# A change to a kernel

A Trainium2 kernel in raw Bass. Each change is traced through the code before it is run; then its result is given, and at the end why.

## The inputs

The reference program's inputs, by name, type and shape:

~~~text
dense_ctx: float32 [2048, 16]
ids: int32 [2048, 40]
tbl_0: float32 [125000, 64]
tbl_1: float32 [1000, 64]
tbl_2: float32 [12500, 64]
tbl_3: float32 [1000, 64]
tbl_4: float32 [125000, 64]
tbl_5: float32 [1250, 64]
tbl_6: float32 [125000, 64]
tbl_7: float32 [1250, 64]
tbl_8: float32 [1000, 64]
tbl_9: float32 [1000, 64]
tbl_10: float32 [1000, 64]
tbl_11: float32 [1000, 64]
tbl_12: float32 [1000, 64]
tbl_13: float32 [1000, 64]
tbl_14: float32 [1000, 64]
tbl_15: float32 [1250, 64]
tbl_16: float32 [1250, 64]
tbl_17: float32 [12500, 64]
tbl_18: float32 [1000, 64]
tbl_19: float32 [1000, 64]
tbl_20: float32 [1250, 64]
tbl_21: float32 [1000, 64]
tbl_22: float32 [1000, 64]
tbl_23: float32 [1250, 64]
tbl_24: float32 [12500, 64]
tbl_25: float32 [12500, 64]
tbl_26: float32 [12500, 64]
tbl_27: float32 [1250, 64]
tbl_28: float32 [1000, 64]
tbl_29: float32 [1000, 64]
tbl_30: float32 [12500, 64]
tbl_31: float32 [1250, 64]
tbl_32: float32 [12500, 64]
tbl_33: float32 [1250, 64]
tbl_34: float32 [1250, 64]
tbl_35: float32 [1250, 64]
tbl_36: float32 [1250, 64]
tbl_37: float32 [1250, 64]
tbl_38: float32 [1250, 64]
tbl_39: float32 [1250, 64]
W_top1: float32 [796, 512]
b_top1: float32 [512]
W_top2: float32 [512, 256]
b_top2: float32 [256]
W_top3: float32 [256, 1]
L0_rec_W: float32 [780, 64, 64]
~~~

## The kernel

This version passes the check below.

~~~python
import concourse.bass as bass
from concourse import mybir
from contextlib import ExitStack
BATCH, FIELDS, DIM = 2048, 40, 64
PAIRS = FIELDS * (FIELDS - 1) // 2
DENSE, H1, H2 = 16, 512, 256
VOCAB = [125000, 1000, 12500, 1000, 125000, 1250, 125000, 1250, 1000, 1000, 1000, 1000, 1000, 1000, 1000,
         1250, 1250, 12500, 1000, 1000, 1250, 1000, 1000, 1250, 12500, 12500, 12500, 1250, 1000, 1000,
         12500, 1250, 12500, 1250, 1250, 1250, 1250, 1250, 1250, 1250]
P = 128
CB = 512
CHUNKS = BATCH // CB
SUB = CB // P
T = FIELDS // 2
def step_list(blocks):
    steps, visits = [], []
    for lo, hi in blocks:
        for k in range(hi):
            first = len(steps)
            if k % 2 and k > lo:
                steps.append((len(visits), k - 1, None))
                visits[-1][2] = first
            steps += [(len(visits), k, t) for t in range(max(lo, k + 1), hi)]
            visits.append([k, first, len(steps) - 1])
    return steps, visits
N = T * T // 2
ZSTEPS = 32
ZG = -(-N // ZSTEPS)
DENSE_ROW = 96
LASTK = DENSE_ROW + DENSE
WS = 5
WSLOTS = N // WS
WRING = 4
RAWRING = 2
WCOLS = 2 * P
XRING = 4
GRING = 4
PRING = 4
UBUF = 3
TSTEPS = T // 2
LAG = 2
M1, M2 = H1 // P, H2 // P
TOP_GROUPS = M1 + M2 + 1
TOP_AT = 2
BATCHES = N // 2
def z_place(n, h):
    g = n // ZSTEPS
    s = 2 * (n - g * ZSTEPS) + h
    ways = 3 if g == ZG - 1 else 4
    return g, s % ways, s // ways
def pair(i, j):
    return i * FIELDS - i * (i + 1) // 2 + (j - i - 1)
TOPS = ([(1, m, q, q == ZG - 1) for m in range(M1) for q in range(ZG)] +
        [(2, m, q, q == M1 - 1) for m in range(M2) for q in range(M1)] +
        [(3, 0, q, q == M2 - 1) for q in range(M2)])
class Plan:
    def __init__(self, first, prefetch):
        self.first = first
        self.steps, self.visits = step_list([(0, 4), (4, 8), (8, 12), (12, T)] if first else [(0, T)])
        assert len(self.steps) == N and len(self.visits) % XRING == 0
        where = {s[1:]: n for n, s in enumerate(step_list([(0, T)])[0])}
        self.image = [where[s[1:]] for s in self.steps]
        out = []
        tops = [] if first else list(TOPS)
        own = 0
        staged = 0 if first else 2
        split = 0
        later = []
        ahead = [84 + 12 * i if first else 12 + 19 * i for i in range(TSTEPS)]
        def need(t):
            nonlocal own
            while first and own <= t // 2:
                out.append(("transpose", 0, own))
                own += 1
        for n, (v, k, t) in enumerate(self.steps):
            need(k + 1 if t is None else t)
            while later and later[0][0] <= n:
                out.append(later.pop(0)[1])
            while staged < len(self.visits) and self.visits[max(staged - 2, 0)][1] <= n and (
                    not first or self.visits[staged][0] // 2 < own):
                out.append(("stage", 0, staged))
                later.append((n if staged <= v + 1 else n + 2, ("spread", 0, staged)))
                staged += 1
            while later and later[0][0] <= n:
                out.append(later.pop(0)[1])
            while first and split < WSLOTS and (split - WRING + 1) * WS <= n:
                out.append(("split", split))
                split += 1
            if n >= TOP_AT and tops:
                out.append(("top", tops.pop(0)))
            out.append(("pairs", n))
            if prefetch and n in ahead:
                out.append(("transpose", 1, ahead.index(n)))
            if n % 2 and n >= LAG + 1:
                out.append(("sum", (n - 1 - LAG) // 2))
        assert staged == len(self.visits) and not later
        out += [("sum", j) for j in range((N - LAG) // 2, BATCHES)]
        if prefetch:
            out += [("stage", 1, 0), ("stage", 1, 1), ("spread", 1, 0), ("spread", 1, 1)]
        out.append(("last z",))
        self.order = out
        uses = [o for o in out if o[0] in ("pairs", "transpose")]
        self.buffer = {o: i % UBUF for i, o in enumerate(uses)}
        self.before = {o: uses[i - UBUF] if i >= UBUF else None for i, o in enumerate(uses)}
    def z_rows(self):
        out = []
        for n, (_, k, t) in enumerate(self.steps):
            for h in (0, 1):
                g, c, q = z_place(n, h)
                row = g * P + 32 * c + 2 * q
                if t is None:
                    out.append((row + 1, pair(2 * (k + h), 2 * (k + h) + 1)))
                else:
                    out += [(row + e, pair(2 * k + h, 2 * t + e)) for e in (0, 1)]
        return out
FIRST, MIDDLE, LAST = Plan(True, True), Plan(False, True), Plan(False, False)
def visits_before(c):
    if isinstance(c, int) and c == 0:
        return 0
    return len(FIRST.visits) + (c - 1) * T
def pair_tower(nc, ids, tables, w_pairs, dense, w1_first, w1_rest, b1, w2, b2, w3, y):
    f32, f32r = mybir.dt.float32, mybir.dt.float32r
    i32, u32 = mybir.dt.int32, mybir.dt.uint32
    ALU = mybir.AluOpType
    ACT = mybir.ActivationFunctionType
    ctx = ExitStack()
    with ctx:
        def sb(name, shape, dt=f32):
            return ctx.enter_context(nc.sbuf_tensor(name, shape, dt))
        def sem(name):
            return ctx.enter_context(nc.semaphore(name))
        w_split = nc.dram_tensor("w_split", (P, N * WCOLS), f32, kind="Internal").ap()
        weights = sb("weights", [P, WRING, WS * WCOLS], f32r)
        staged = sb("staged", [P, XRING, 2, 2, CB], f32r)
        index = sb("index", [P, CHUNKS * SUB * FIELDS], i32)
        index_now = sb("index_now", [P, SUB * FIELDS], i32)
        gathered = sb("gathered", [P, GRING, SUB, 2 * DIM])
        emb = sb("emb", [P, 2 * T, CB])
        prod = sb("prod", [P, PRING, 2, CB])
        z = sb("z", [P, ZG, CB])
        hidden = sb("hidden", [P, (M1 + M2) * CB])
        h1 = hidden[:, 0:M1 * CB].rearrange("p (m n) -> p m n", m=M1)
        h2 = hidden[:, M1 * CB:(M1 + M2) * CB].rearrange("p (m n) -> p m n", m=M2)
        raw = hidden[:, 0:RAWRING * WS * WCOLS].rearrange("p (r n) -> p r n", r=RAWRING)
        ysb = sb("ysb", [1, CB])
        w1s = sb("w1s", [P, ZG, H1])
        w2s = sb("w2s", [P, M1, H2])
        w3s = sb("w3s", [P, M2])
        b1s = sb("b1s", [P, M1])
        b2s = sb("b2s", [P, M2])
        ident = sb("ident", [P, P])
        band = sb("band", [P, 62])
        u = ctx.enter_context(nc.psum_tensor("u", [P, UBUF, 2, CB], f32))
        zacc = ctx.enter_context(nc.psum_tensor("zacc", [P, CB], f32))
        tacc = ctx.enter_context(nc.psum_tensor("tacc", [P, CB], f32))
        index_loaded = sem("index_loaded")
        index_copied = sem("index_copied")
        small_loaded = sem("small_loaded")
        w1_loaded = sem("w1_loaded")
        dense_loaded = sem("dense_loaded")
        ident_made = sem("ident_made")
        band_made = sem("band_made")
        raw_loaded = [sem(f"raw_loaded{i}") for i in range(RAWRING)]
        high_ready = sem("high_ready")
        split_ready = sem("split_ready")
        w_stored = [sem(f"w_stored{i}") for i in range(WRING)]
        w_loaded = [sem(f"w_loaded{i}") for i in range(WRING)]
        rows_gathered = [sem(f"rows_gathered{i}") for i in range(GRING)]
        rows_transposed = sem("rows_transposed")
        emb_ready = sem("emb_ready")
        x_high = sem("x_high")
        x_low = sem("x_low")
        staged_ready = sem("staged_ready")
        u_ready = sem("u_ready")
        prod_ready = sem("prod_ready")
        sums_done = sem("sums_done")
        z_copied = sem("z_copied")
        top_ready = sem("top_ready")
        top_copied = sem("top_copied")
        out_stored = sem("out_stored")
        block = ctx.enter_context(nc.Block())
        def emb_base(c, ahead):
            if isinstance(c, int):
                return (c + ahead) % 2 * T
            return (c - 1) * T if ahead else (2 - c) * T
        def alone(engine, c):
            if not isinstance(c, int):
                engine.nop(nofuse=True)
        def chunks(engine, body):
            body(0, FIRST)
            with engine.Fori(1, CHUNKS - 1) as c:
                body(c, MIDDLE)
            body(CHUNKS - 1, LAST)
        @block.sync
        def _(sp):
            sp.dma_start(index[:, :], ids[:, :]).then_inc(index_loaded, 16)
            def load_raw(s):
                if s >= RAWRING:
                    sp.wait_ge(split_ready, s - RAWRING + 1)
                for r in range(WS):
                    at = FIRST.image[s * WS + r] * WCOLS
                    for half in (0, 1):
                        sp.dma_start(raw[half * DIM:(half + 1) * DIM, s % RAWRING, r * WCOLS:(r + 1) * WCOLS],
                                     w_pairs[:, at:at + WCOLS]).then_inc(raw_loaded[s % RAWRING], 16)
            for s in range(RAWRING):
                load_raw(s)
            sp.dma_start(w2s[:, :, :], w2).then_inc(small_loaded, 16)
            sp.dma_start(w3s[:, :], w3).then_inc(small_loaded, 16)
            sp.dma_start(b1s[:, :], b1).then_inc(small_loaded, 16)
            sp.dma_start(b2s[:, :], b2).then_inc(small_loaded, 16)
            sp.dma_start(w1s[:, :, :], w1_first).then_inc(w1_loaded, 16)
            for s in range(WSLOTS):
                sp.wait_ge(split_ready, s + 1)
                for r in range(WS):
                    at = FIRST.image[s * WS + r] * WCOLS
                    sp.dma_start(w_split[:, at:at + WCOLS], weights[:, s % WRING, r * WCOLS:(r + 1) * WCOLS].bitcast(f32)
                                 ).then_inc(w_stored[s % WRING], 16)
                if s + RAWRING < WSLOTS:
                    load_raw(s + RAWRING)
            for i in range(WRING):
                sp.wait_ge(w_stored[i], WSLOTS // WRING * WS * 16)
            def load(c):
                for s in range(WSLOTS):
                    sp.wait_ge(u_ready, c * N + (s - WRING + 1) * WS)
                    sp.dma_start(weights[:, s % WRING, :].bitcast(f32),
                                 w_split[:, s * WS * WCOLS:(s + 1) * WS * WCOLS]).then_inc(w_loaded[s % WRING], 16)
            with sp.Fori(1, CHUNKS) as c:
                load(c)
        @block.gpsimd
        def _(pool):
            pool.memset(ident[:, :], 0.0).then_inc(ident_made, 1)
            pool.wait_ge(ident_made, 1)
            pool.affine_select(out=ident[:, :], in_=ident[:, :], compare_op=ALU.not_equal, fill=1.0, base=0,
                               pattern=[[-1, P]], channel_multiplier=1).then_inc(ident_made, 1)
            pool.wait_ge(index_loaded, 16)
            def gather_chunk(c):
                if not (isinstance(c, int) and c == 0):
                    for i in range(GRING):
                        pool.wait_ge(rows_gathered[i], c * (T // GRING * 2 * SUB * 16))
                pool.tensor_copy(index_now[:, :], index[:, bass.ds(c * SUB * FIELDS, SUB * FIELDS)]
                                 ).then_inc(index_copied, 1)
                pool.wait_ge(index_copied, c + 1)
                for t in range(T):
                    if not (isinstance(c, int) and c == 0 and t < GRING):
                        pool.wait_ge(rows_transposed, c * TSTEPS + (t - GRING) // 2 + 1)
                    alone(pool, c)
                    for s in range(SUB):
                        for e in (0, 1):
                            f = 2 * t + e
                            col = s * FIELDS + f
                            pool.indirect_dma_start(
                                out=gathered[:, t % GRING, s, e * DIM:(e + 1) * DIM], out_offset=None,
                                in_=tables[f],
                                in_offset=bass.IndirectOffsetOnAxis(
                                    ap=index_now[:, col:col + 1].bitcast(u32), axis=0),
                            ).then_inc(rows_gathered[t % GRING], 16)
            gather_chunk(0)
            with pool.Fori(1, CHUNKS) as c:
                gather_chunk(c)
        def slot_is_new(c, v):
            return isinstance(c, int) and c == 0 and v < XRING
        def staged_slot_free(engine, c, v, plan):
            if v >= XRING:
                engine.wait_ge(u_ready, c * N + plan.visits[v - XRING][2] + 1)
            elif not slot_is_new(c, v):
                engine.wait_ge(u_ready, (c - 1) * N + last_use(v) + 1)
        def last_use(v):
            return max(p.visits[len(p.visits) - XRING + v][2] for p in (FIRST, MIDDLE))
        @block.scalar
        def _(act):
            def copy_emb(c, ahead, i, plan):
                act.wait_ge(rows_transposed, (c + ahead) * TSTEPS + i + 1)
                if not (isinstance(c, int) and c + ahead < 2):
                    act.wait_ge(prod_ready, (c + ahead - 1) * N)
                alone(act, c)
                nc.scalar.activation(emb[:, bass.ds(emb_base(c, ahead) + 2 * i, 2), :],
                                     u[:, plan.buffer["transpose", ahead, i], :, :], ACT.Copy).then_inc(emb_ready, 1)
            def stage(c, ahead, v, plan):
                k = MIDDLE.visits[v][0] if ahead else plan.visits[v][0]
                act.wait_ge(emb_ready, (c + ahead) * TSTEPS + k // 2 + 1)
                staged_slot_free(act, c + ahead, v, plan)
                alone(act, c)
                for e in (0, 1):
                    x = emb[e * DIM:(e + 1) * DIM, bass.ds(emb_base(c, ahead) + k, 1), :].rearrange("p o n -> p (o n)")
                    for half in (0, 1):
                        ins = nc.scalar.activation(staged[half * DIM:(half + 1) * DIM, v % XRING, e, 0, :], x,
                                                   ACT.Copy)
                ins.then_inc(x_high, 1)
            def spread(c, ahead, v):
                act.wait_ge(x_low, visits_before(c + ahead) + v + 1)
                for e in (0, 1):
                    low = staged[:, v % XRING, e, 1, :]
                    ins = nc.scalar.activation(low[(1 - e) * DIM:(2 - e) * DIM, :],
                                               low[e * DIM:(e + 1) * DIM, :].bitcast(f32), ACT.Copy)
                ins.then_inc(staged_ready, 1)
            def split_high(s):
                act.wait_ge(raw_loaded[s % RAWRING], (s // RAWRING + 1) * 2 * WS * 16)
                if s >= WRING:
                    act.wait_ge(u_ready, (s - WRING + 1) * WS)
                    act.wait_ge(w_stored[s % WRING], s // WRING * WS * 16)
                nc.scalar.activation(weights[:, s % WRING, :], raw[:, s % RAWRING, :], ACT.Copy
                                     ).then_inc(high_ready, 1)
            def copy_z(c, g):
                act.wait_ge(sums_done, c * BATCHES + min((g + 1) * ZSTEPS // 2, BATCHES))
                if g == 0 and not (isinstance(c, int) and c == 0):
                    act.wait_ge(top_ready, (c - 1) * TOP_GROUPS + M1)
                rows = DENSE_ROW if g == ZG - 1 else P
                nc.scalar.activation(z[0:rows, g, :], zacc[0:rows, :], ACT.Copy).then_inc(z_copied, 1)
                if g == 0:
                    act.dma_start(z[DENSE_ROW:LASTK, ZG - 1, :],
                                  dense[:, bass.ds(c * CB, CB)]).then_inc(dense_loaded, 16)
            def copy_top(c, item):
                layer, m, _, _ = item
                done = {1: 0, 2: M1, 3: M1 + M2}[layer] + m
                act.wait_ge(top_ready, c * TOP_GROUPS + done + 1)
                if layer == 1:
                    ins = nc.scalar.activation(h1[:, m, :], tacc[:, :], ACT.Relu, bias=b1s[:, m:m + 1])
                elif layer == 2:
                    ins = nc.scalar.activation(h2[:, m, :], tacc[:, :], ACT.Relu, bias=b2s[:, m:m + 1])
                else:
                    ins = nc.scalar.activation(ysb[0:1, :], tacc[0:1, :], ACT.Copy)
                ins.then_inc(top_copied, 1)
                if layer == 3:
                    act.wait_ge(top_copied, (c + 1) * TOP_GROUPS)
                    act.dma_start(y[:, bass.ds(c * CB, CB)], ysb[0:1, :]).then_inc(out_stored, 16)
                    act.wait_ge(out_stored, (c + 1) * 16)
            def body(c, plan):
                for o in plan.order:
                    if o[0] == "transpose":
                        copy_emb(c, o[1], o[2], plan)
                    elif o[0] == "stage":
                        stage(c, o[1], o[2], plan)
                    elif o[0] == "spread":
                        spread(c, o[1], o[2])
                    elif o[0] == "split":
                        split_high(o[1])
                    elif o[0] == "sum" and (o[1] + 1) * 2 % ZSTEPS == 0:
                        copy_z(c, (o[1] + 1) * 2 // ZSTEPS - 1)
                    elif o[0] == "last z":
                        copy_z(c, ZG - 1)
                    elif o[0] == "top" and o[1][3]:
                        copy_top(c - 1, o[1])
                        if o[1][0] == 1 and o[1][1] == M1 - 1 and plan is MIDDLE:
                            act.dma_start(w1s[:, :, :], w1_rest).then_inc(w1_loaded, 16)
            act.wait_ge(small_loaded, 4 * 16)
            chunks(act, body)
            for item in TOPS:
                if item[3]:
                    copy_top(CHUNKS - 1, item)
        @block.vector
        def _(dve):
            dve.memset(band[:, :], 0.0).then_inc(band_made, 1)
            dve.wait_ge(band_made, 1)
            dve.memset(band[0:DIM, 30:31], 1.0).then_inc(band_made, 1)
            dve.memset(band[DIM:P, 31:32], 1.0).then_inc(band_made, 1)
            def low_parts(c, ahead, v, plan):
                k = MIDDLE.visits[v][0] if ahead else plan.visits[v][0]
                dve.wait_ge(x_high, visits_before(c + ahead) + v + 1)
                alone(dve, c)
                for e in (0, 1):
                    own = slice(e * DIM, (e + 1) * DIM)
                    x = emb[own, bass.ds(emb_base(c, ahead) + k, 1), :].rearrange("p o n -> p (o n)")
                    ins = nc.vector.tensor_tensor(staged[own, v % XRING, e, 1, :], x,
                                                  staged[own, v % XRING, e, 0, :].bitcast(f32), ALU.subtract)
                ins.then_inc(x_low, 1)
            def split_low(s):
                dve.wait_ge(high_ready, s + 1)
                w = weights[DIM:P, s % WRING, :]
                nc.vector.tensor_tensor(w, raw[DIM:P, s % RAWRING, :], w.bitcast(f32), ALU.subtract
                                        ).then_inc(split_ready, 1)
            def multiply(c, n, plan):
                _, k, t = plan.steps[n]
                if plan is FIRST:
                    dve.wait_ge(emb_ready, (k + 1 if t is None else t) // 2 + 1)
                elif n == 0:
                    dve.wait_ge(emb_ready, (c + 1) * TSTEPS)
                dve.wait_ge(u_ready, c * N + n + 1)
                if not (isinstance(c, int) and c * N + n < PRING):
                    dve.wait_ge(sums_done, c * BATCHES + (n - PRING) // 2 + 1)
                alone(dve, c)
                if t is None:
                    x = emb[:, bass.ds(emb_base(c, 0) + k, 2), :]
                else:
                    x = emb[:, bass.ds(emb_base(c, 0) + t, 1), :].broadcast_to([P, 2, CB])
                nc.vector.tensor_tensor(prod[:, n % PRING, :, :], u[:, plan.buffer["pairs", n], :, :], x,
                                        ALU.mult).then_inc(prod_ready, 1)
            def body(c, plan):
                for o in plan.order:
                    if o[0] == "stage":
                        low_parts(c, o[1], o[2], plan)
                    elif o[0] == "split":
                        split_low(o[1])
                    elif o[0] == "pairs":
                        multiply(c, o[1], plan)
            chunks(dve, body)
        @block.tensor
        def _(pe):
            def transpose_step(c, ahead, i, b):
                for h in (0, 1):
                    t = 2 * i + h
                    turns = (c + ahead) * (T // GRING) + t // GRING + 1
                    pe.wait_ge(rows_gathered[t % GRING], turns * (2 * SUB * 16))
                    for s in range(SUB):
                        last = nc.tensor.transpose(u[:, b, h, s * P:(s + 1) * P],
                                                   gathered[:, t % GRING, s, :], ident[:, :])
                last.then_inc(rows_transposed, 1)
            def pair_step(c, n, plan):
                v, k, t = plan.steps[n]
                s = n // WS
                if n % WS == 0:
                    if plan is FIRST:
                        pe.wait_ge(split_ready, s + 1)
                    else:
                        pe.wait_ge(w_loaded[s % WRING], ((c - 1) * (WSLOTS // WRING) + s // WRING + 1) * 16)
                if n == plan.visits[v][1] or n == 0:
                    pe.wait_ge(staged_ready, visits_before(c) + v + 1)
                for h in (0, 1):
                    w0 = (n % WS * 2 + h) * P
                    w = weights[:, s % WRING, w0:w0 + P]
                    x = staged[:, (v if t is not None else v - 1 + h) % XRING, h if t is not None else 0, :, :]
                    for part in (0, 1):
                        last = nc.tensor.matmul(u[:, plan.buffer["pairs", n], h, :], w, x[:, part, :],
                                                start=(part == 0), stop=(part == 1))
                last.then_inc(u_ready, 1)
            def sum_step(c, j):
                pe.wait_ge(prod_ready, c * N + 2 * j + 2)
                if j % (ZSTEPS // 2) == 0 and not (isinstance(c, int) and c == 0 and j == 0):
                    pe.wait_ge(z_copied, c * ZG + j // (ZSTEPS // 2))
                for n in (2 * j, 2 * j + 1):
                    for h in (0, 1):
                        g, cg, q = z_place(n, h)
                        end = not any(z_place(s // 2, s % 2)[:2] == (g, cg) for s in range(2 * n + h + 1, 2 * N))
                        last = nc.tensor.matmul(zacc[32 * cg:32 * cg + 32, :], band[:, 30 - 2 * q:62 - 2 * q],
                                                prod[:, n % PRING, h, :], start=(q == 0), stop=end)
                last.then_inc(sums_done, 1)
            def top_step(c, item):
                layer, m, q, end = item
                if q == 0:
                    group = {1: 0, 2: M1, 3: M1 + M2}[layer] + m
                    if not (isinstance(c, int) and c == 0 and group == 0):
                        if isinstance(c, int) or group:
                            pe.wait_ge(top_copied, c * TOP_GROUPS + group)
                if layer == 1 and m == 0:
                    pe.wait_ge(z_copied, c * ZG + q + 1)
                    if q == 0:
                        pe.wait_ge(w1_loaded, (min(c, 2) + 1) * 16 if isinstance(c, int) else (c + 1) * 16)
                    if q == ZG - 1:
                        pe.wait_ge(dense_loaded, (c + 1) * 16)
                if layer == 1:
                    rows = LASTK if q == ZG - 1 else P
                    last = nc.tensor.matmul(tacc[:, :], w1s[0:rows, q, m * P:(m + 1) * P], z[0:rows, q, :],
                                            start=(q == 0), stop=end)
                elif layer == 2:
                    last = nc.tensor.matmul(tacc[:, :], w2s[:, q, m * P:(m + 1) * P], h1[:, q, :],
                                            start=(q == 0), stop=end)
                else:
                    last = nc.tensor.matmul(tacc[0:1, :], w3s[:, q:q + 1], h2[:, q, :], start=(q == 0), stop=end)
                if end:
                    last.then_inc(top_ready, 1)
            pe.wait_ge(ident_made, 2)
            pe.wait_ge(band_made, 3)
            pe.wait_ge(small_loaded, 4 * 16)
            def body(c, plan):
                begun = False
                for o in plan.order:
                    if o[0] in ("pairs", "transpose"):
                        if not begun and plan is not FIRST:
                            pe.wait_ge(emb_ready, (c + 1) * TSTEPS)
                            pe.wait_ge(prod_ready, c * N)
                        begun = True
                        if plan.before[o]:
                            if plan.before[o][0] == "pairs":
                                pe.wait_ge(prod_ready, c * N + plan.before[o][1] + 1)
                            else:
                                pe.wait_ge(emb_ready, (c + plan.before[o][1]) * TSTEPS + plan.before[o][2] + 1)
                    if o[0] == "pairs":
                        pair_step(c, o[1], plan)
                    elif o[0] == "transpose":
                        transpose_step(c, o[1], o[2], plan.buffer[o])
                    elif o[0] == "sum":
                        sum_step(c, o[1])
                    elif o[0] == "top":
                        top_step(c - 1, o[1])
            chunks(pe, body)
            for item in TOPS:
                top_step(CHUNKS - 1, item)
def kernel(**inputs):
    import numpy as np
    import concourse.bacc as bacc
    from concourse.bass_utils import run_bass_kernel_spmd
    nc = bacc.Bacc("TRN2", target_bir_lowering=False, num_devices=1)
    arrays = {}
    def given(name, a):
        a = np.ascontiguousarray(a)
        arrays[name] = a
        return nc.dram_tensor(name, a.shape, mybir.dt.from_np(a.dtype), kind="ExternalInput").ap()
    ids = np.asarray(inputs["ids"])
    ids = given("ids", ids.reshape(CHUNKS * SUB, P, FIELDS).transpose(1, 0, 2).reshape(P, -1))
    tables = [given(f"tbl_{f}", np.asarray(inputs[f"tbl_{f}"])) for f in range(FIELDS)]
    w = np.asarray(inputs["L0_rec_W"])
    w_pairs = np.zeros((DIM, N, 2, P), w.dtype)
    for n, (_, k, t) in enumerate(MIDDLE.steps):
        for h in (0, 1):
            if t is None:
                w_pairs[:, n, h, DIM:] = w[pair(2 * (k + h), 2 * (k + h) + 1)]
            else:
                for e in (0, 1):
                    w_pairs[:, n, h, e * DIM:(e + 1) * DIM] = w[pair(2 * k + h, 2 * t + e)]
    w_pairs = given("w_pairs", w_pairs.reshape(DIM, N * WCOLS))
    top1 = np.asarray(inputs["W_top1"])
    w1 = []
    for name, plan in (("w_top1_first", FIRST), ("w_top1_rest", MIDDLE)):
        rows = np.zeros((ZG * P, H1), top1.dtype)
        for row, p in plan.z_rows():
            rows[row] = top1[p]
        rows[(ZG - 1) * P + DENSE_ROW:(ZG - 1) * P + LASTK] = top1[PAIRS:]
        w1.append(given(name, rows.reshape(ZG, P, H1).transpose(1, 0, 2)))
    w2 = given("w_top2", np.asarray(inputs["W_top2"]).reshape(M1, P, H2).transpose(1, 0, 2))
    w3 = given("w_top3", np.asarray(inputs["W_top3"]).reshape(M2, P).T)
    b1 = given("b_top1", np.asarray(inputs["b_top1"]).reshape(M1, P).T)
    b2 = given("b_top2", np.asarray(inputs["b_top2"]).reshape(M2, P).T)
    dense = given("dense", np.asarray(inputs["dense_ctx"]).T)
    y = nc.dram_tensor("y", (BATCH, 1), mybir.dt.float32, kind="ExternalOutput").ap()
    pair_tower(nc, ids, tables, w_pairs, dense, w1[0], w1[1], b1, w2, b2, w3, y.rearrange("b o -> o b"))
    r = run_bass_kernel_spmd(nc, [arrays], core_ids=[0])
    return r.results[0]["y"]
~~~

## The check

Each version is built for the chip and then run in the instruction-level simulator with its race detector on. The run must end, and the outputs must be finite and agree with the reference within bounds. A version can fail by a data race, a semaphore race, a deadlock, NaN or inf, wrong values, a read of memory that it has not written, or a refusal by the build. The simulator fills memory that was never written with NaN and refuses most reads of bytes that still belong to an earlier tile.

## Change 1, to the kernel above

~~~diff
--- before.py
+++ after.py
@@ -66,7 +66,9 @@
         staged = 0 if first else 2
         split = 0
         later = []
-        ahead = [84 + 12 * i if first else 12 + 19 * i for i in range(TSTEPS)]
+        ahead = [84 + 12 * i if first else 24 + 17 * i for i in range(TSTEPS)]
+        queue = [(t, e) for t in range(GRING) for e in (0, 1)] if prefetch else []
+        self.owner = ["vector"] * WSLOTS
         def need(t):
             nonlocal own
             while first and own <= t // 2:
@@ -85,15 +87,21 @@
                 out.append(later.pop(0)[1])
             while first and split < WSLOTS and (split - WRING + 1) * WS <= n:
                 out.append(("split", split))
+                if own == TSTEPS and split % 2:
+                    self.owner[split] = "gpsimd"
                 split += 1
             if n >= TOP_AT and tops:
                 out.append(("top", tops.pop(0)))
             out.append(("pairs", n))
             if prefetch and n in ahead:
-                out.append(("transpose", 1, ahead.index(n)))
+                i = ahead.index(n)
+                out.append(("transpose", 1, i))
+                queue += [(t, e) for t in (2 * i + GRING, 2 * i + GRING + 1) if t < T for e in (0, 1)]
+            if queue and n % 3 == 0 and (not first or own == TSTEPS):
+                out.append(("gather",) + queue.pop(0))
             if n % 2 and n >= LAG + 1:
                 out.append(("sum", (n - 1 - LAG) // 2))
-        assert staged == len(self.visits) and not later
+        assert staged == len(self.visits) and not later and not queue
         out += [("sum", j) for j in range((N - LAG) // 2, BATCHES)]
         if prefetch:
             out += [("stage", 1, 0), ("stage", 1, 1), ("spread", 1, 0), ("spread", 1, 1)]
@@ -113,6 +121,8 @@
                 else:
                     out += [(row + e, pair(2 * k + h, 2 * t + e)) for e in (0, 1)]
         return out
+def split_count(s):
+    return FIRST.owner[:s + 1].count(FIRST.owner[s])
 FIRST, MIDDLE, LAST = Plan(True, True), Plan(False, True), Plan(False, False)
 def visits_before(c):
     if isinstance(c, int) and c == 0:
@@ -162,14 +172,15 @@
         band_made = sem("band_made")
         raw_loaded = [sem(f"raw_loaded{i}") for i in range(RAWRING)]
         high_ready = sem("high_ready")
-        split_ready = sem("split_ready")
+        split_ready = {"vector": sem("split_by_vector"), "gpsimd": sem("split_by_gpsimd")}
         w_stored = [sem(f"w_stored{i}") for i in range(WRING)]
         w_loaded = [sem(f"w_loaded{i}") for i in range(WRING)]
         rows_gathered = [sem(f"rows_gathered{i}") for i in range(GRING)]
         rows_transposed = sem("rows_transposed")
         emb_ready = sem("emb_ready")
         x_high = sem("x_high")
-        x_low = sem("x_low")
+        x_low_first = sem("x_low_first")
+        x_low_rest = sem("x_low_rest")
         staged_ready = sem("staged_ready")
         u_ready = sem("u_ready")
         prod_ready = sem("prod_ready")
@@ -191,12 +202,27 @@
             with engine.Fori(1, CHUNKS - 1) as c:
                 body(c, MIDDLE)
             body(CHUNKS - 1, LAST)
+        def low_parts(engine, c, ahead, v, plan):
+            k = MIDDLE.visits[v][0] if ahead else plan.visits[v][0]
+            engine.wait_ge(x_high, visits_before(c + ahead) + v + 1)
+            alone(engine, c)
+            for e in (0, 1):
+                own = slice(e * DIM, (e + 1) * DIM)
+                x = emb[own, bass.ds(emb_base(c, ahead) + k, 1), :].rearrange("p o n -> p (o n)")
+                ins = engine.tensor_tensor(staged[own, v % XRING, e, 1, :], x,
+                                           staged[own, v % XRING, e, 0, :].bitcast(f32), ALU.subtract)
+            ins.then_inc(x_low_first if plan is FIRST and not ahead else x_low_rest, 1)
+        def split_low(engine, s):
+            engine.wait_ge(high_ready, s + 1)
+            w = weights[DIM:P, s % WRING, :]
+            engine.tensor_tensor(w, raw[DIM:P, s % RAWRING, :], w.bitcast(f32), ALU.subtract
+                                 ).then_inc(split_ready[FIRST.owner[s]], 1)
         @block.sync
         def _(sp):
             sp.dma_start(index[:, :], ids[:, :]).then_inc(index_loaded, 16)
             def load_raw(s):
                 if s >= RAWRING:
-                    sp.wait_ge(split_ready, s - RAWRING + 1)
+                    sp.wait_ge(split_ready[FIRST.owner[s - RAWRING]], split_count(s - RAWRING))
                 for r in range(WS):
                     at = FIRST.image[s * WS + r] * WCOLS
                     for half in (0, 1):
@@ -210,7 +236,7 @@
             sp.dma_start(b2s[:, :], b2).then_inc(small_loaded, 16)
             sp.dma_start(w1s[:, :, :], w1_first).then_inc(w1_loaded, 16)
             for s in range(WSLOTS):
-                sp.wait_ge(split_ready, s + 1)
+                sp.wait_ge(split_ready[FIRST.owner[s]], split_count(s))
                 for r in range(WS):
                     at = FIRST.image[s * WS + r] * WCOLS
                     sp.dma_start(w_split[:, at:at + WCOLS], weights[:, s % WRING, r * WCOLS:(r + 1) * WCOLS].bitcast(f32)
@@ -233,30 +259,40 @@
             pool.affine_select(out=ident[:, :], in_=ident[:, :], compare_op=ALU.not_equal, fill=1.0, base=0,
                                pattern=[[-1, P]], channel_multiplier=1).then_inc(ident_made, 1)
             pool.wait_ge(index_loaded, 16)
-            def gather_chunk(c):
+            def copy_index(c):
                 if not (isinstance(c, int) and c == 0):
                     for i in range(GRING):
                         pool.wait_ge(rows_gathered[i], c * (T // GRING * 2 * SUB * 16))
+                alone(pool, c)
                 pool.tensor_copy(index_now[:, :], index[:, bass.ds(c * SUB * FIELDS, SUB * FIELDS)]
                                  ).then_inc(index_copied, 1)
                 pool.wait_ge(index_copied, c + 1)
-                for t in range(T):
-                    if not (isinstance(c, int) and c == 0 and t < GRING):
-                        pool.wait_ge(rows_transposed, c * TSTEPS + (t - GRING) // 2 + 1)
-                    alone(pool, c)
-                    for s in range(SUB):
-                        for e in (0, 1):
-                            f = 2 * t + e
-                            col = s * FIELDS + f
-                            pool.indirect_dma_start(
-                                out=gathered[:, t % GRING, s, e * DIM:(e + 1) * DIM], out_offset=None,
-                                in_=tables[f],
-                                in_offset=bass.IndirectOffsetOnAxis(
-                                    ap=index_now[:, col:col + 1].bitcast(u32), axis=0),
-                            ).then_inc(rows_gathered[t % GRING], 16)
-            gather_chunk(0)
-            with pool.Fori(1, CHUNKS) as c:
-                gather_chunk(c)
+            def gather(c, t, e):
+                if not (isinstance(c, int) and c == 0 and t < GRING):
+                    pool.wait_ge(rows_transposed, c * TSTEPS + (t - GRING) // 2 + 1)
+                pool.nop(nofuse=True)
+                for s in range(SUB):
+                    col = s * FIELDS + 2 * t + e
+                    pool.indirect_dma_start(
+                        out=gathered[:, t % GRING, s, e * DIM:(e + 1) * DIM], out_offset=None,
+                        in_=tables[2 * t + e],
+                        in_offset=bass.IndirectOffsetOnAxis(ap=index_now[:, col:col + 1].bitcast(u32), axis=0),
+                    ).then_inc(rows_gathered[t % GRING], 16)
+            copy_index(0)
+            for t in range(T):
+                for e in (0, 1):
+                    gather(0, t, e)
+            def body(c, plan):
+                for o in plan.order:
+                    if o[0] == "gather":
+                        if o[1:] == (0, 0):
+                            copy_index(c + 1)
+                        gather(c + 1, o[1], o[2])
+                    elif o[0] == "split" and plan.owner[o[1]] == "gpsimd":
+                        split_low(pool, o[1])
+                    elif o[0] == "stage" and not (plan is FIRST and o[1] == 0):
+                        low_parts(pool, c, o[1], o[2], plan)
+            chunks(pool, body)
         def slot_is_new(c, v):
             return isinstance(c, int) and c == 0 and v < XRING
         def staged_slot_free(engine, c, v, plan):
@@ -287,7 +323,10 @@
                                                    ACT.Copy)
                 ins.then_inc(x_high, 1)
             def spread(c, ahead, v):
-                act.wait_ge(x_low, visits_before(c + ahead) + v + 1)
+                if isinstance(c, int) and c + ahead == 0:
+                    act.wait_ge(x_low_first, v + 1)
+                else:
+                    act.wait_ge(x_low_rest, (c + ahead - 1) * T + v + 1)
                 for e in (0, 1):
                     low = staged[:, v % XRING, e, 1, :]
                     ins = nc.scalar.activation(low[(1 - e) * DIM:(2 - e) * DIM, :],
@@ -353,21 +392,6 @@
             dve.wait_ge(band_made, 1)
             dve.memset(band[0:DIM, 30:31], 1.0).then_inc(band_made, 1)
             dve.memset(band[DIM:P, 31:32], 1.0).then_inc(band_made, 1)
-            def low_parts(c, ahead, v, plan):
-                k = MIDDLE.visits[v][0] if ahead else plan.visits[v][0]
-                dve.wait_ge(x_high, visits_before(c + ahead) + v + 1)
-                alone(dve, c)
-                for e in (0, 1):
-                    own = slice(e * DIM, (e + 1) * DIM)
-                    x = emb[own, bass.ds(emb_base(c, ahead) + k, 1), :].rearrange("p o n -> p (o n)")
-                    ins = nc.vector.tensor_tensor(staged[own, v % XRING, e, 1, :], x,
-                                                  staged[own, v % XRING, e, 0, :].bitcast(f32), ALU.subtract)
-                ins.then_inc(x_low, 1)
-            def split_low(s):
-                dve.wait_ge(high_ready, s + 1)
-                w = weights[DIM:P, s % WRING, :]
-                nc.vector.tensor_tensor(w, raw[DIM:P, s % RAWRING, :], w.bitcast(f32), ALU.subtract
-                                        ).then_inc(split_ready, 1)
             def multiply(c, n, plan):
                 _, k, t = plan.steps[n]
                 if plan is FIRST:
@@ -386,10 +410,10 @@
                                         ALU.mult).then_inc(prod_ready, 1)
             def body(c, plan):
                 for o in plan.order:
-                    if o[0] == "stage":
-                        low_parts(c, o[1], o[2], plan)
-                    elif o[0] == "split":
-                        split_low(o[1])
+                    if o[0] == "stage" and plan is FIRST and o[1] == 0:
+                        low_parts(dve, c, o[1], o[2], plan)
+                    elif o[0] == "split" and plan.owner[o[1]] == "vector":
+                        split_low(dve, o[1])
                     elif o[0] == "pairs":
                         multiply(c, o[1], plan)
             chunks(dve, body)
@@ -409,7 +433,7 @@
                 s = n // WS
                 if n % WS == 0:
                     if plan is FIRST:
-                        pe.wait_ge(split_ready, s + 1)
+                        pe.wait_ge(split_ready[FIRST.owner[s]], split_count(s))
                     else:
                         pe.wait_ge(w_loaded[s % WRING], ((c - 1) * (WSLOTS // WRING) + s // WRING + 1) * 16)
                 if n == plan.visits[v][1] or n == 0:
~~~

### Trace

1. The diff, hunk by hunk.
- `Plan`: the MIDDLE transposes move to `24 + 17 * i`. A `queue` of (t, e) gathers and a list `self.owner` appear.
- Order loop: odd splits after `own == TSTEPS` go to "gpsimd". A ("gather", t, e) entry is placed where `n % 3 == 0`. The closing assert adds `not queue`.
- `split_count(s)`: the rank of slot s among its owner's slots.
- Semaphores: `split_ready` becomes two, and `x_low` becomes `x_low_first` and `x_low_rest`.
- `low_parts` and `split_low` become shared functions that take an engine; they touch `staged`, `emb`, `weights` and `raw`.
- SP: two waits now use `split_ready[owner]` with `split_count`.
- Pool: `gather_chunk` splits into `copy_index` and `gather`. Chunk 0 is gathered up front; later chunks, some splits and most low parts follow `plan.order`.
- ACT: `spread` waits on one of the two new semaphores.
- DVE: keeps the FIRST low parts and the vector-owned splits.
- PE: the slot wait in FIRST uses the owner's semaphore.

2. Build-time lists for FIRST. The blocks hold 8, 24, 40 and 128 steps, so N = 200 and block (12, 20) starts at n=72 with k=0, t=12. Step 78 has t=18, and `while first and own <= t // 2` then raises `own` to 10. Gathers therefore start at n=78, and pop j falls at n = 78 + 3j. The queue starts with 8 entries; transpose i, at 84 + 12i, pushes four more for i = 0..7. That makes 40 entries, with pop 39 at n=195. An entry j >= 8 is pushed before it is popped (j=8 is pushed at 84 and popped at 102), so the queue never runs dry early and ends empty. The assert holds.

3. The same list for MIDDLE. The 8 initial entries pop at n=0..21. Pushes at 24, 41, 58, 75, 92, 109, 126 and 143 are each drained before the next, the last at 153. LAST has an empty queue. The t=2i, 2i+1 gathers always precede transpose i there: i=2 at n=58 needs t=4,5, popped at 24..33. This closes for MIDDLE.

4. Split counts. A split s is placed when `(split - WRING + 1) * WS <= n`, so at n = 5(s-3) for s >= 3. Slot 19 is placed at n=80 with `own` = 10 and is odd, so it is the first on "gpsimd". From there odd slots fall at n = 80, 90, 100, 110 and so on. `split_count(19)` = 1 and `split_count(20)` = 20 (slots 0..18 and 20). Each owner increments its own semaphore in slot order, so each count names one slot. `split_low` on Pool still waits `high_ready, s + 1`, so `weights` is written by ACT first. `raw` is reloaded only after the owner's increment: `split_ready[FIRST.owner[s - RAWRING]]`. No race is found here.

5. Operands on Pool. `split_low` uses `weights[DIM:P]` and `raw[DIM:P]`, all SBUF from partition 64; `low_parts` uses SBUF halves of `emb` and `staged`. The Trainium skill's GPSIMD reference forbids PSUM to that engine, and neither function names PSUM. Each engine core stays in its own partitions.

6. Gather ring reuse. For chunk 1, t=0 the wait is `1*10 + (0-4)//2 + 1` = 9: chunk 0's transpose step 8, which read t=16, is done. For t=2 it is 10. For t=4 it is 11, meaning transpose 0 of chunk 1. `copy_index(1)` first waits for 5*8*16 = 640 on each `rows_gathered`, so no gather still reads `index_now`. These close.

7. Does Pool now sit behind work that itself needs a later gather? Transpose i in FIRST stands at n = 84 + 12i and needs t=2i, 2i+1, that is pops up to j = 4i+3, at n = 87 + 12i. The last gather it needs therefore follows it by three steps in the order. That is harmless only while Pool waits on nothing between the two positions that depends on this transpose.

8. Trial i=0: transpose at 84, last gather at 87. Pool's entries between are gather (1,0) at 84 and (1,1) at 87; split 20 at n=85 is even and belongs to the vector engine. The pool reaches (1,1). Trial i=1: transpose at 96, last gather (3,1) at 99. Split 22 at n=95 is even, and split 23 comes at n=100. Split 21 at n=90 needs `u_ready` 90, reached before the transpose. Both trips pass.

9. Trial i=2: transpose at n=108. Pops 8..11 are (4,0) at 102, (4,1) at 105, (5,0) at 108 and (5,1) at 111. Split 25 is placed at n = 5*22 = 110, is odd, and `own == TSTEPS`, so `owner[25]` = "gpsimd". Pool's order is gather (5,0), split 25, gather (5,1).

10. The waits around it.
- Pool at split 25: `engine.wait_ge(high_ready, s + 1)`, so 26.
- ACT gives increment 26 in `split_high(25)`, which waits `act.wait_ge(u_ready, (s - WRING + 1) * WS)` = 110, and stands behind `copy_emb` for transpose 2, which waits `rows_transposed` 13.
- PE gives `rows_transposed` 13 in transpose 2. For t=5 that waits `rows_gathered[1]` at turns = 5 + 1 + 1 = 7, so 7*8*16 = 896.

11. Can 896 be met otherwise? Ring entry 1 receives 640 from chunk 0, 128 from chunk 1's t=1 and 64 from (5,0), which is 832. The other 64 come from the four DMAs of (5,1), which Pool issues only after split 25. The next user of entry 1, t=9, comes later still on Pool. PE cannot pass to pairs 109 either, so `u_ready` stops at 109 (pairs 0..108), below 110. DVE cannot make increment 26 of `high_ready`; only ACT does.

12. The cycle is closed: Pool waits for ACT, ACT for PE, PE for Pool. All three streams are in program order and the counts are fixed, so timing does not change it.

13. Remaining places. `x_low_rest` counts run v+1 within chunk 1 after the FIRST lookahead, then (c + ahead - 1)*20 + v + 1; Pool alone increments it, in order. `x_low_first` is incremented by DVE alone. Nothing there fails earlier in the run.

14. Weighing: the one fault found is certain, in chunk 0 near n=108..111, before any output is stored. No race, bad operand or unwritten read was found ahead of it. The forecast is a deadlock among Pool, ACT and PE at split 25.

Verdict before the run: it deadlocks (chance of passing: 3 in 100).

### Result

The version failed with a data race.

~~~text
RaceCondition: Serialization hazard (Pool instruction with Q7 core 4 reading SBUF partitions 64-79 then Pool instruction with Q7 core 0 reading SBUF partitions 64-79): the earlier instruction completes at semaphore $120 >= 704 and engine Pool has only waited for $120 >= 640 when the current instruction issues; two Q7 cores both reading, or both writing, the same 16 SBUF partitions at the same time can corrupt data and hang the Pool engine (seen on trn2 hardware). Make the Pool engine wait for the earlier instruction's completion before it issues the current one.
Earlier instruction:
I-1488 :  PL DMACopy out=[dt.float32@gathered_set+384:[[2048, 128], [1, 64]]] in=[dt.float32@tbl_0_set:[[64, 125000], [1, 64]], dt.uint32@index_now_set+120:[[160, 128], [1, 1]], R[Pool_last_index_1486]] queue=qPoolDynamic mode=Copy oob_is_err=True cce_op=AluOpType.bypass single_packet=False ant_dge_precooked=False  update:S[rows_gathered0]+=16
Current instruction:
I-1490 :  PL TensorTensor wait:S[high_ready]>=20 out=[dt.float32r@weights_set+331520:[[5120, 64], [1, 1280]]] in=[dt.float32@hidden_set+197888:[[3072, 64], [1, 1280]], dt.float32@weights_set+331520:[[5120, 64], [1, 1280]]] op=AluOpType.subtract  update:S[split_by_gpsimd]++1
~~~

## Trying a fix

The message pairs the gather of t=0, e=0, s=3 (`index_now`+120, final count 704 = 640 + 4*16) with `split_low(19)`. Q7 cores count from an operand's start partition: the gather reads 64-79 on core 4, while `weights[DIM:P]` and `raw[DIM:P]` read them on core 0. Moving `split_low` to Pool set this off; step 5 misjudged it. The `e` = 1 half of `low_parts` has the same slip, as does a gather or `copy_index` after such a subtract. A repair needs completion waits or explicit drains in both directions if the work stays on Pool, and one on `affine_select`; `body` knows every count. Steps 9 to 12 also found a deadlock: transpose i at 84 + 12i precedes its last gather at 87 + 12i. Starting at 90 puts every gather first.

~~~diff
--- before.py
+++ after.py
@@ -67,5 +67,5 @@
         split = 0
         later = []
-        ahead = [84 + 12 * i if first else 24 + 17 * i for i in range(TSTEPS)]
+        ahead = [90 + 12 * i if first else 24 + 17 * i for i in range(TSTEPS)]
         queue = [(t, e) for t in range(GRING) for e in (0, 1)] if prefetch else []
         self.owner = ["vector"] * WSLOTS
@@ -259,4 +259,5 @@
             pool.affine_select(out=ident[:, :], in_=ident[:, :], compare_op=ALU.not_equal, fill=1.0, base=0,
                                pattern=[[-1, P]], channel_multiplier=1).then_inc(ident_made, 1)
+            pool.wait_ge(ident_made, 2)
             pool.wait_ge(index_loaded, 16)
             def copy_index(c):
@@ -284,4 +285,10 @@
                     gather(0, t, e)
             def body(c, plan):
+                issued = [0] * GRING
+                pending = set()
+                def settle():
+                    for i in sorted(pending):
+                        pool.wait_ge(rows_gathered[i], (c + 1) * (T // GRING * 2 * SUB * 16) + issued[i] * SUB * 16)
+                    pending.clear()
                 for o in plan.order:
                     if o[0] == "gather":
@@ -289,8 +296,14 @@
                             copy_index(c + 1)
                         gather(c + 1, o[1], o[2])
+                        issued[o[1] % GRING] += 1
+                        pending.add(o[1] % GRING)
                     elif o[0] == "split" and plan.owner[o[1]] == "gpsimd":
+                        settle()
                         split_low(pool, o[1])
+                        pool.wait_ge(split_ready["gpsimd"], split_count(o[1]))
                     elif o[0] == "stage" and not (plan is FIRST and o[1] == 0):
+                        settle()
                         low_parts(pool, c, o[1], o[2], plan)
+                        pool.wait_ge(x_low_rest, (c + o[1] - 1) * T + o[2] + 1)
             chunks(pool, body)
         def slot_is_new(c, v):
~~~

`settle` waits only for DMAs already issued, and the following waits only for Pool's own subtract, so none can close a cycle. FIRST and MIDDLE end with stages after their last gather, so `pending` may start empty in the body that follows. With transposes at 90 + 12i, the last stands at 198 < 200, its gathers end at 195, and the queue empties. The remaining risk is a hidden refusal or race in the moved work or the extra register-based waits; the counts otherwise agree. Chance of passing: 83 in 100.

The patched version passed the check.

The run confirms that the patched version passes; it was not run on a chip. The patch cures both faults and keeps Pool's splits and low parts. It gives up overlap of Pool's subtracts with gathers, and delays FIRST's transposes six steps. "A repair needs" a wait on `affine_select` is false: PE waits `ident_made` 2, and Pool's `rows_transposed` waits follow it. Between consecutive subtracts the completion wait is surplus. No hunk was tested alone.

## Why change 1 failed

Before the change both subtracts ran on DVE, and Pool's index copy stood between waits. For the second fault: an in-order engine must meet each gather before any entry that waits, through other engines, for a transpose needing that gather.

On a chip. The rule comes from the message, which reports it seen on trn2 hardware, so a chip would be exposed to corruption or a hang too.

The trace in hindsight. Step 5 went wrong: "Each engine core stays in its own partitions." It assumed the fixed core map for an operand that starts at partition 64, and never set that operand beside a DMA in flight. Step 6 checked `index_now` only against the next `copy_index`, not against compute placed between gathers. The trace's own numbers held the pair: gather (0,0) at n=78, split 19 at n=80, and no `rows_gathered` wait between them. Step 4's "No race is found here", said of the splits, and step 14's finding of no race ahead of the deadlock are therefore wrong.

The deadlock of steps 9 to 12 recounts correctly. It is a second fault by the code, which no run showed, since the race at split 19 comes first. The patched version lacks it: transpose i of FIRST stands at 90 + 12i, after its last gather at 87 + 12i, though Pool still does the odd splits.

To carry over. When compute moves onto Pool among indirect DMAs, count its Q7 cores from each operand's start partition and look for a completion wait between each gather and the compute, in both directions.
